# A change to a kernel

A Trainium2 kernel in raw Bass. Each change is traced through the code before it is run; then its result is given, and at the end why.

## The inputs

From the reference program:

~~~python
kernel_name = 'mk_xattn_ffn_d1_seqx_r4_f78b94'
~~~

The reference program's inputs, by name, type and shape:

~~~text
x: float32 [4, 512, 256]
ctx_1024: float32 [4, 1024, 256]
mask_BxS2_ik0: int32 [4, 1024]
L0_xattn_w_q: float32 [256, 256]
L0_xattn_w_k: float32 [256, 256]
L0_xattn_w_v: float32 [256, 256]
L0_xattn_w_o: float32 [256, 256]
L0_ffn_ln1_weight: float32 [256]
L0_ffn_ln1_bias: float32 [256]
L0_ffn_ln2_weight: float32 [256]
L0_ffn_ln2_bias: float32 [256]
L0_ffn_qkv_weight: float32 [384, 256]
L0_ffn_proj_weight: float32 [256, 256]
L0_ffn_router_weight: float32 [8, 256]
L0_ffn_moe_w1: float32 [8, 256, 512]
L0_ffn_moe_w2: float32 [8, 512, 256]
~~~

## The kernel

This version passes the check below. Parts that the changes do not touch are left out, as marked.

~~~python
import numpy as np
import collections
import concourse.bass as bass
from concourse import mybir
from contextlib import ExitStack
F32 = mybir.dt.float32
F32R = mybir.dt.float32r
BF16 = mybir.dt.bfloat16
I32 = mybir.dt.int32
U32 = mybir.dt.uint32
ALU = mybir.AluOpType
ACT = mybir.ActivationFunctionType
AX = mybir.AxisListType
P = 128
B, SQ, SK, D = 4, 512, 1024, 256
H, DK = 16, 16
KC = D // P
QT, KT = SQ // P, SK // P
NT = B * QT
# ... lines 20 to 32 left out
def attention_order():
    def maxes(quad):
        return [("max", quad, hp, qt, kh) for hp in range(2) for qt in range(QT) for kh in range(2)] + [("nm", quad), ("mxt", quad)]
    before = [("rate", 0), ("xn", 0), ("w", "q"), ("c", 0, 1), ("w", "k"), ("xT", 0), ("k", 0, 1, 0), ("k", 0, 1, 1), ("rope", 0, 1), ("c", 0, 0),
# ... lines 37 to 58 left out
    def place(time):
# ... lines 60 to 62 left out
        first, last = when(max(8 * (quad - 1) - LEAD, 0)), when(8 * quad - LEAD)
# ... lines 64 to 78 left out
    after = [("moments", 0), ("out", QUADS - 1), ("oT", B - 1), ("oP", B - 1, 0), ("oP", B - 1, 1)]
    order = before + [j for now in steps for what, j in now if what in ("job", "finish")] + after
    index = {j: n for n, j in enumerate(order)}
    assert len(index) == len(timed) + len(before) + len(after)
    for b in range(1, B):
        assert index[("xT", b)] < index[("out", 4 * (b - 1))]
        assert b < 2 or index[("oT", b - 2)] < index[("xn", b)] and index[("oP", b - 2, 1)] < index[("xT", b)]
        assert index[("q", b, 1)] < index.get(("oT", b - 1), len(order))
        assert all(index[("v", b - 1, g, 1)] < index[("c", b, g)] for g in range(2))
    return order, index, before, steps, after
def cross_attention(nc, ctx, io, xt, wide, narrow, values, ident, mv1, split_dram):
    order, index, before, group_steps, after = attention_order()
    def sb(name, shape, dt=F32):
        return ctx.enter_context(nc.sbuf_tensor(name, shape, dt))
    def sem(name):
        return ctx.enter_context(nc.semaphore(name))
# ... lines 95 to 99 left out
    keep = [sb(f"keep{i}", [P, 512]) for i in range(2)]
    stats = sb("stats", [P, NT, 6])
# ... lines 102 to 104 left out
    rstd = sb("rstd", [P, NT])
# ... lines 106 to 125 left out
    ones = outT[0:2, :]
# ... lines 127 to 132 left out
    x_in = [sem(f"x_in{b}") for b in range(B)]
    w_in = {w: sem(f"w{w}_in") for w in "qkvo"}
    ident_in, mask_in = sem("ident_in"), sem("mask_in")
    tab_in = [sem(f"tab_in{i}") for i in range(2)]
    c_in, first_in, quad_in = sem("c_in"), sem("first_in"), sem("quad_in")
    ones_set, ones_in, mask_set = sem("ones_set"), sem("ones_in"), sem("mask_set")
    shut_out = [sem(f"shut_out{b}") for b in range(B)]
    keep_in = [sem(f"keep_in{i}") for i in range(2)]
    stack_in = [sem(f"stack_in{i}") for i in range(3)]
    split_in, split_out = [[sem(f"split_{n}{i}") for i in range(3)] for n in ("in", "out")]
    maxrow_in = [sem(f"maxrow_in{i}") for i in range(2)]
    turned_out = [sem(f"turned_out{i}") for i in range(3)]
    values_prepared = sem("values_prepared")
    var_set, std_set = sem("var_set"), sem("std_set")
    dve_step, pool_step = sem("dve_step"), sem("pool_step")
    pe_done, dve_done, act_done, pool_done = sem("pe_done"), sem("dve_done"), sem("act_done"), sem("pool_done")
    score_ready, exp_done, pv_done, outT_set = sem("score_ready"), sem("exp_done"), sem("pv_done"), sem("outT_set")
# ... lines 150 to 173 left out
    for now in group_steps:
# ... lines 175 to 178 left out
    def by_pe(j):
        return pe_done, pe_no[j]
    def by_act(j):
        return act_done, act_no[j]
# ... lines 183 to 195 left out
        return by_act(j) if in_ring(j) and not (j[0] in ("q", "k") and turned_by_dve(j)) else by_dve(j)
# ... lines 197 to 213 left out
    def kept(j):
# ... lines 215 to 354 left out
    def _(pool):
        steps = [0]
        def step(ins):
            steps[0] += 1
            ins.then_inc(pool_step, 1)
        def settle():
            pool.wait_ge(pool_step, steps[0])
# ... lines 362 to 371 left out
        for j in order:
# ... lines 373 to 384 left out
            else:
                b, part = j[1:]
# ... lines 387 to 397 left out
        def fetch(n):
            src, chunks, cols, _ = pieces[n]
# ... lines 400 to 420 left out
    def _(act):
        def load_weight(w):
            act.dma_start(wraw[w], io["w" + w].rearrange("(k p) n -> p k n", p=P)).then_inc(w_in[w], 16)
        load_weight("q")
        load_weight("k")
        act.dma_start(ident[:, :], io["ident"]).then_inc(ident_in, 16)
        for w in "vo":
            load_weight(w)
        def job(j):
            kind = j[0]
            if kind == "rate":
                tiles = slice(0, QT) if j[1] == 0 else slice(QT, NT)
# ... lines 433 to 436 left out
            if kind == "w":
                act.wait_ge(w_in[j[1]], 16)
                nc.scalar.activation(w_hi[j[1]][:, :, :], wraw[j[1]], ACT.Copy).then_inc(act_done, 1)
                return
            act.wait_ge(*by_pe(j))
            slot = slot_of(j)
            if kind in ("xT", "oT"):
# ... lines 444 to 446 left out
                dst, src = xT_hi[:, :, :], slot[:, :, :]
            elif kind in ("q", "k"):
                b, part, eo = (j[1], 2, j[2]) if kind == "q" else j[1:]
# ... lines 450 to 452 left out
                dst, src = turn_a[set_of(b, part)][:, eo, :], slot
            elif kind == "v":
# ... lines 455 to 460 left out
                dst, src = vaug[b % 2][:, kt:kt + 2, :, 0:DK], slot.rearrange("p (k h d) -> p k h d", k=2, h=H)
            else:
# ... lines 463 to 465 left out
                dst, src = mxp[:, :], slot[0:8, :]
            nc.scalar.activation(dst, src, ACT.Copy).then_inc(act_done, 1)
        def exponential(n):
# ... lines 469 to 471 left out
            nc.scalar.activation(probs[:, n % NP, :], narrow[ring_no["score", n] % 3][:, :], ACT.Exp, scale=DK ** -0.5).then_inc(exp_done, 1)
        def take_out(quad):
            act.wait_ge(pv_done, 8 * (quad + 1))
            if quad >= 1:
                act.wait_ge(*by_pe(("out", quad - 1)))
            nc.scalar.activation(outT[:, :], values[:, :], ACT.Copy).then_inc(outT_set, 1)
        for j in before:
            job(j)
        act.wait_ge(ones_in, 12 * 16)
        act.wait_ge(*sets_stored(("rope", 0, 2)))
        for w in ("v", "o"):
            act.wait_ge(*by_pool(("w", w)))
        for now in group_steps:
            for what, j in now:
                if what == "score":
                    exponential(j)
                elif what == "weigh" and j % 8 == 7:
                    take_out(j // 8)
                elif what in ("job", "finish"):
                    job(j)
        take_out(QUADS - 1)
        for j in after:
            job(j)
    @block.vector
    def _(dve):
        steps = [0]
        def step(ins):
            steps[0] += 1
            ins.then_inc(dve_step, 1)
        def settle():
            dve.wait_ge(dve_step, steps[0])
# ... lines 503 to 520 left out
        for j in order:
# ... lines 522 to 565 left out
            elif kind == "rope":
                b, part = j[1:]
# ... lines 568 to 617 left out
    def _(pe):
        pe.wait_ge(ident_in, 16)
        def product(out, left, right, part=None):
# ... lines 621 to 713 left out
        def score(n):
# ... lines 715 to 721 left out
            nc.tensor.matmul(narrow[ring_no["score", n] % 3][:, :], kst[u % 3][r:r + R_ALL, h, P * kt:P * kt + P],
                             qst[u % 3][r:r + R_ALL, h, :], start=True, stop=True).then_inc(score_ready, 1)
# ... lines 724 to 739 left out
        for now in group_steps:
# ... lines 741 to 754 left out
E_, F, EH = 8, 512, 4
FC = F // P
REP = H // EH
QKV = D + 2 * EH * DK
LEAST = -3.4028234663852886e38
# ... lines 760 to 770 stand in the diff
        needs[item] = [i for i in after if i[1] >= 0]
    for j in range(QT):
        add(("first", j), ("rates", 0), ("T", j - 1, KC - 1))
        add(("keep", j), ("rates", 0), ("res", j - 2), ("n2", j - 2), ("qkvout", j, B - 1))
        for k in range(KC):
            add(("T", j, k), ("first", j), ("Thi", j, 0) if k else ("Thi", j - 1, KC - 1))
            add(("Thi", j, k), ("T", j, k), ("qkv", j - 1, B - 1), ("Tlo", j - 1, k))
# ... lines 778 to 784 stand in the diff
            add(("qkvout", j, s), ("qkv", j, s), ("mix", j - 2, B - 1), ("v0", j - 2))
# ... lines 786 to 795 left out
        add(("shares", j), ("exps", j))
        add(("res", j), ("hadd", j, 1), ("hadd", j, 0))
# ... lines 798 to 810 stand in the diff
        ready = [i for i in needs if i not in ended and all(n in ended for n in needs[i])]
        def begin(i):
            return max([free[work[i[0]][0]]] + [ended[n] + 0.25 for n in needs[i]])
        item = min(ready, key=lambda i: (begin(i), i[1]))
        engine, cost = work[item[0]]
        free[engine] = ended[item] = begin(item) + cost
        order.append((begin_of(ended, item, cost), item))
# ... lines 818 to 824 stand in the diff
    def sb(name, shape, dt=F32):
        return ctx.enter_context(nc.sbuf_tensor(name, shape, dt))
# ... lines 827 to 837 stand in the diff
    stats = sb("stats2", [P, B, 6])
# ... lines 839 to 868 stand in the diff
    proj_bank = narrow[2]
    router_bank, rank_bank, total_bank = values[:, 0:B * E_], values[:, B * E_:2 * B * E_], values[:, 2 * B * E_:2 * B * E_ + E_]
    xv = xt[:, :, :].rearrange("p (s t) d -> p s t d", s=B)
# ... lines 872 to 884 stand in the diff
            if item[0] in kinds:
# ... lines 886 to 889 left out
    def by_pe(*item):
        return pe_done, pe_no[item]
    def by_act(*item):
        return act_done, act_no[item]
    def by_dve(*item):
        return dve_done, dve_no[item]
    def shared(j, s, a):
# ... lines 897 to 902 stand in the diff
    @block.sync
    def _(sp):
        def load_expert(e):
            for i, (hi, lo) in enumerate((w1, w2)):
                for n, dst in enumerate((hi, lo)):
                    sp.dma_start(dst[:, e, :, :].rearrange("p k n -> p (k n)").bitcast(F32), split_dram[("w1", "w2")[i]][e][n]).then_inc(expert_in, 16)
        sp.dma_start(lncol[:, :, :], io["lncol"]).then_inc(first_in, 16)
# ... lines 910 to 936 stand in the diff
    @block.gpsimd
    def _(pool):
        sum_rows = out.rearrange("(s t p) d -> t p s d", s=B, p=P)
        for item in order:
            if item[0] == "res":
                j = item[1]
                pool.wait_ge(*by_dve("hadd", j, 0))
                pool.wait_ge(*by_dve("hadd", j, 1))
                pool.wait_ge(x_out, 16 * QT)
                pool.dma_start(sum_rows[j], hs[j % 2][:, :, :], accum_op=ALU.add).then_inc(sum_out[j], 16)
# ... lines 947 to 957 stand in the diff
            kind = item[0]
            if kind == "root":
                j, r = item[1:]
                act.wait_ge(*by_dve(("moments", "again", "stats")[r], j))
                if r < 2:
                    nc.scalar.activation(std1[:, :, :], var1[:, :, :], ACT.Sqrt).then_inc(act_done, 1)
                else:
                    nc.scalar.activation(std[:, :], varc[:, :], ACT.Sqrt).then_inc(act_done, 1)
            elif kind == "first":
                j = item[1]
                act.wait_ge(*by_dve("rates", 0))
                if j > 0:
                    act.wait_ge(*by_pe("T", j - 1, KC - 1))
# ... lines 971 to 999 left out
            elif kind == "Ahi":
                j, c = item[1:]
                act.wait_ge(*by_pe("ao", j, B - 1))
                if j > 0:
                    act.wait_ge(*by_pe("proj", j - 1, B - 1))
                nc.scalar.activation(aT_hi[:, c, :], ao_banks[c], ACT.Copy).then_inc(act_done, 1)
            elif kind == "keep":
                j = item[1]
                if j > 1:
                    act.wait_ge(*by_act("n2", j - 2))
# ... lines 1010 to 1012 left out
                last.then_inc(act_done, 1)
# ... lines 1014 to 1031 stand in the diff
    @block.vector
    def _(dve):
        steps = [0]
        def step(ins):
            steps[0] += 1
            ins.then_inc(dve_step, 1)
        def settle():
            dve.wait_ge(dve_step, steps[0])
# ... lines 1040 to 1048 left out
        for item in order:
# ... lines 1050 to 1084 left out
            elif kind == "score":
                j, s = item[1:]
                part = prod[:, SLOT[s]:SLOT[s] + s + 1, :]
# ... lines 1088 to 1130 left out
            elif kind == "rn":
                j = item[1]
                dve.wait_ge(*by_act("root", j, 2))
                if j > 0:
                    dve.wait_ge(*by_act("n2", j - 1))
# ... lines 1136 to 1141 stand in the diff
                lv = router_bank.rearrange("p (s e) -> p s e", e=E_)
                step(nc.vector.tensor_reduce(lmax[:, :], lv, axis=AX.X, op=ALU.max))
                settle()
                last = nc.vector.tensor_tensor(logits[:, :, :], lv, per_tile(lmax[:, :]), ALU.subtract)
            elif kind == "gates":
# ... lines 1147 to 1153 stand in the diff
                    step(nc.vector.max(best[:, s, :], logits[:, s, :]))
# ... lines 1155 to 1162 left out
            elif kind == "place":
# ... lines 1164 to 1167 left out
                dve.wait_ge(*by_pe("rank", j))
# ... lines 1169 to 1175 stand in the diff
                step(nc.vector.tensor_tensor(base[(j + 1) % 2][:, :], base[j % 2][:, :], total_bank, ALU.add))
                settle()
# ... lines 1178 to 1184 stand in the diff
        step(nc.vector.tensor_copy(tiles_i[:, :], tiles_f[:, :]))
        settle()
        step(nc.vector.tensor_scalar(tiles_i[:, :], tiles_i[:, :], 7, None, ALU.arith_shift_right))
# ... lines 1188 to 1210 stand in the diff
        def product(dst, hi, lo, cols, w_hi, w_lo):
# ... lines 1212 to 1215 left out
        def token_tile(s):
            return slice(P * s, P * s + P)
        for item in order:
# ... lines 1219 to 1221 left out
            j = item[1]
# ... lines 1223 to 1233 stand in the diff
                pe.wait_ge(small_in[0], 32)
                if (j, s) >= (0, 2):
                    pe.wait_ge(*by_act("qkvout", j - (s < 2), (s + 2) % B))
                last = product(qkv_banks[s % 2], yT_hi, yT_lo, token_tile(s), qkvw_hi, qkvw_lo)
            elif kind == "ao":
                s = item[2]
                pe.wait_ge(*(by_dve("mix", j, s) if s > 0 else by_act("v0", j)))
                if j > 0:
                    pe.wait_ge(*by_dve("Alo", j - 1, KC - 1))
# ... lines 1243 to 1245 left out
            elif kind == "proj":
# ... lines 1247 to 1249 left out
                if (j, s) >= (0, 2):
                    pe.wait_ge(*by_dve("hadd", j - (s < 2), 1 - s // 2))
                last = product(proj_bank[:, D * (s % 2):D * (s % 2) + D], aT_hi, aT_lo, token_tile(s), projw_hi, projw_lo)
            elif kind == "router":
                pe.wait_ge(*by_act("full2", j, KC - 1))
                pe.wait_ge(router_in, 16)
                if j > 0:
                    pe.wait_ge(*by_dve("place", j - 1))
                for s in range(B):
                    for k in range(KC):
                        last = nc.tensor.matmul(router_bank[:, E_ * s:E_ * s + E_], full2[:, k, token_tile(s)], router[:, k, :], start=k == 0, stop=k == KC - 1)
# ... lines 1261 to 1284 stand in the diff
    hT_hi, hT_lo = ([sb(f"h_{n}{i}", [P, FC, P], F32R) for i in range(2)] for n in ("hi", "lo"))
    res = [sb(f"res{i}", [P, D]) for i in range(SLOTS)]
    y_banks = [wide[0][:, i, 0:D].rearrange("p (k t) -> p k t", k=KC) for i in range(2)]
# ... lines 1288 to 1331 stand in the diff
            act.wait_ge(y_turned, n + 1)
# ... lines 1333 to 1355 left out
                split_y(n + 1)
# ... lines 1357 to 1362 stand in the diff
        def split_h(n):
            dve.wait_ge(h_hi_set, n + 1)
# ... lines 1365 to 1379 stand in the diff
        weigh(TILES - 1)
# ... lines 1381 to 1387 stand in the diff
                last = nc.tensor.transpose(y_banks[n % 2][:, k, :], y[n % SLOTS][:, P * k:P * k + P], ident[:, :])
            last.then_inc(y_turned, 1)
# ... lines 1390 to 1417 left out
        experts = {0: load(0)}
# ... lines 1419 to 1427 left out
def tables():
# ... lines 1429 to 1431 left out
    turn = np.stack([c, s], axis=1).reshape(P, 2, 2, 512).transpose(0, 2, 1, 3)
# ... lines 1433 to 1445 stand in the diff
        wide = [ctx.enter_context(nc.psum_tensor(f"wide{i}", [P, 2, 512], F32)) for i in range(2)]
        narrow = [ctx.enter_context(nc.psum_tensor(f"narrow{i}", [P, 512], F32)) for i in range(3)]
        values = ctx.enter_context(nc.psum_tensor("values", [P, 512], F32))
        ident = ctx.enter_context(nc.sbuf_tensor("ident", [P, P], F32))
        mv1 = ctx.enter_context(nc.sbuf_tensor("mv1", [P, QT, B, 2], F32))
# ... lines 1451 to 1468 stand in the diff
    a = {k: np.asarray(v) for k, v in inputs.items()}
    T = np.ascontiguousarray
    arrays = {
# ... lines 1472 to 1481 left out
        "lncol": T(np.stack([a["L0_ffn_ln1_weight"], a["L0_ffn_ln1_bias"], a["L0_ffn_ln2_weight"],
# ... lines 1483 to 1489 stand in the diff
    r = _run(nc, [{"in_" + n: v for n, v in arrays.items()}], core_ids=[0])
    return r.results[0]["out"].reshape(B, SQ, D)
~~~

## The check

Each version is built for the chip and then run in the instruction-level simulator with its race detector on. The run must end, and the outputs must be finite and agree with the reference within bounds. A version can fail by a data race, a semaphore race, a deadlock, NaN or inf, wrong values, a read of memory that it has not written, or a refusal by the build. The simulator fills memory that was never written with NaN and refuses most reads of bytes that still belong to an earlier tile.

## Change 1, to the kernel above

~~~diff
--- before.py
+++ after.py
@@ -760,11 +760,13 @@
 TOKENS = B * SQ
 TILES = 2 * TOKENS // P + E_ - 1
 ROWS = (E_ - 1) * TOKENS + TILES * P
+WIDE = D + 2
+FAR = 1 << 24
 def second_block_order():
     work = {"moments": ("DVE", 2.2), "root": ("ACT", 0.3), "again": ("DVE", 0.8), "rates": ("DVE", 0.8), "first": ("ACT", 2.1), "T": ("PE", 0.7), "Thi": ("ACT", 1.3), "Tlo": ("DVE", 0.7),
             "qkv": ("PE", 1.3), "qkvout": ("ACT", 0.5), "score": ("DVE", 2.0), "top": ("DVE", 0.9), "exps": ("ACT", 0.6), "shares": ("DVE", 1.4), "v0": ("ACT", 0.4), "mix": ("DVE", 1.2),
             "ao": ("PE", 1.6), "Ahi": ("ACT", 0.6), "Alo": ("DVE", 0.7), "keep": ("ACT", 2.1), "proj": ("PE", 1.0), "hadd": ("DVE", 0.7), "res": ("POOL", 1.0),
-            "stats": ("DVE", 2.1), "rn": ("DVE", 0.4), "n2": ("ACT", 2.1), "T2": ("PE", 0.7), "full2": ("ACT", 0.7), "router": ("PE", 1.3), "lsub": ("DVE", 0.5),
+            "stats": ("DVE", 2.1), "rn": ("DVE", 0.4), "n2": ("ACT", 2.1), "twin": ("DVE", 0.8), "T2": ("PE", 0.7), "full2": ("ACT", 0.7), "router": ("PE", 1.3), "lsub": ("DVE", 0.5),
             "rexp": ("ACT", 0.4), "gates": ("DVE", 2.0), "rank": ("PE", 0.8), "place": ("DVE", 1.5), "scatter": ("POOL", 8.5)}
     needs = {("moments", 0): [], ("root", 0, 0): [("moments", 0)], ("again", 0): [("root", 0, 0)], ("root", 0, 1): [("again", 0)], ("rates", 0): [("root", 0, 1)]}
     def add(item, *after):
@@ -778,7 +780,7 @@
             add(("Tlo", j, k), ("Thi", j, k))
             add(("Ahi", j, k), ("ao", j, B - 1), ("proj", j - 1, B - 1))
             add(("Alo", j, k), ("Ahi", j, k))
-            add(("T2", j, k), ("n2", j), ("full2", j, 0) if k else ("full2", j - 1, KC - 1))
+            add(("T2", j, k), ("n2", j), (("Thi", j, 1) if j == QT - 1 else ("full2", j, 0)) if k else ("full2", j - 1, KC - 1))
             add(("full2", j, k), ("T2", j, k), ("router", j - 1))
         for s in range(B):
             add(("qkv", j, s), ("Tlo", j, KC - 1), ("qkvout", j - (s < 2), (s + 2) % B))
@@ -798,13 +800,14 @@
         add(("stats", j), ("hadd", j, 1), ("hadd", j, 0), ("rn", j - 1))
         add(("root", j, 2), ("stats", j))
         add(("rn", j), ("root", j, 2), ("n2", j - 1))
-        add(("n2", j), ("rn", j), ("T2", j - 1, KC - 1))
+        add(("n2", j), ("rn", j), ("scatter", j - 2))
+        add(("twin", j), ("n2", j))
         add(("router", j), ("full2", j, 0), ("full2", j, KC - 1), ("lsub", j - 1), ("place", j - 1))
         add(("lsub", j), ("router", j), ("place", j - 1))
         add(("rexp", j), ("lsub", j))
         add(("gates", j), ("rexp", j))
         add(("rank", j), ("gates", j))
-        add(("place", j), ("rank", j))
+        add(("place", j), ("rank", j), ("twin", j))
         add(("scatter", j), ("place", j), ("scatter", j - 1))
     free, ended, order = collections.Counter(), {}, []
     while len(ended) < len(needs):
@@ -818,7 +821,7 @@
     return [item for _, item in sorted(order, key=lambda x: x[0])]
 def begin_of(ended, item, cost):
     return ended[item] - cost
-def second_block(nc, ctx, io, xt, wide, narrow, values, w1, w2, split_dram, ident, lncol, mv1, y_dram, meta_dram, out, table):
+def second_block(nc, ctx, io, xt, wide, narrow, values, w1, w2, split_dram, ident, lncol, mv1, list_dram, out, table, keep, far):
     order = second_block_order()
     index = {item: n for n, item in enumerate(order)}
     (w1_hi, w1_lo), (w2_hi, w2_lo) = w1, w2
@@ -827,11 +830,13 @@
     def sem(name):
         return ctx.enter_context(nc.semaphore(name))
     router = sb("router", [P, KC, E_])
-    qkvw_hi, qkvw_lo = sb("qkvw_hi", [P, KC, QKV], F32R), sb("qkvw_lo", [P, KC, QKV], F32R)
-    projw_hi, projw_lo = sb("projw_hi", [P, KC, D], F32R), sb("projw_lo", [P, KC, D], F32R)
-    below, every = sb("below", [P, P]), sb("every", [P, 1])
+    qkvw_hi = w2_hi[:, E_ - 1, :, :].rearrange("p f d -> p (f d)")[:, 0:KC * QKV].rearrange("p (k n) -> p k n", k=KC)
+    qkvw_lo = w2_lo[:, E_ - 1, :, :].rearrange("p f d -> p (f d)")[:, 0:KC * QKV].rearrange("p (k n) -> p k n", k=KC)
+    projw_hi, projw_lo = w2_hi[:, E_ - 2, 0:KC, :], w2_lo[:, E_ - 2, 0:KC, :]
+    below, every = sb("below", [P, P], BF16), sb("every", [P, P], BF16)
     iota = sb("iota", [P, E_])
-    steps39, upto = sb("steps39", [1, TILES]), sb("upto", [1, E_, E_])
+    steps39, upto = sb("steps39", [P, TILES]), sb("upto", [P, E_, E_])
+    lane = sb("lane", [P, 1])
     var1, std1 = sb("var1", [P, QT, B]), sb("std1", [P, QT, B])
     rate1, rate2 = sb("rate1", [P, QT, B]), sb("rate2", [P, QT, B])
     shift1, shift2 = sb("shift1", [P, QT, B]), sb("shift2", [P, QT, B])
@@ -839,30 +844,31 @@
     mv = sb("mv2", [P, B, 2])
     varc, std, rstd, shift = (sb(n, [P, B]) for n in ("varc2", "std2", "rstd2", "shift2c"))
     hs = [sb(f"h{i}", [P, B, D]) for i in range(2)]
-    norm, n2 = sb("norm", [P, B, D]), sb("n2", [P, B, D])
+    norm = sb("norm", [P, B, D])
+    lists = [sb(f"lists{i}", [P, 2, B, WIDE]) for i in range(2)]
     full, full2 = sb("full", [P, KC, 512]), sb("full2", [P, KC, 512])
     yT_hi, yT_lo = w1_hi[:, E_ - 2, :, :], w1_lo[:, E_ - 2, :, :]
     aT_hi, aT_lo = w1_hi[:, E_ - 1, :, :], w1_lo[:, E_ - 1, :, :]
     qkvs = [sb(f"qkv{i}", [P, B, QKV]) for i in range(2)]
     SLOT = (0, 1, 3, 6)
     prod = sb("prod", [P, 10, D])
-    stats1 = n2[:, 0, 0:QT * 6].rearrange("p (t n) -> p t n", n=6)
+    stats1 = norm[:, 0, 0:QT * 6].rearrange("p (t n) -> p t n", n=6)
     sc, share = sb("sc", [P, B, B, H]), sb("share", [P, B - 1, B, H])
     top, den = sb("top", [P, B - 1, H]), sb("den", [P, B - 1, H])
     logits = sb("logits", [P, B, E_])
     lmax, gsum = sb("lmax", [P, B]), sb("gsum", [P, B])
     best = sb("best", [P, B, 8])
     which = sb("which", [P, B, 8], U32)
-    chosen, both = sb("chosen", [P, 2, B, E_]), sb("both", [P, B, E_])
+    chosen, both = sb("chosen", [P, 2, B, E_]), sb("both", [P, B, E_], BF16)
     base = [sb(f"base{i}", [P, E_]) for i in range(2)]
     pos, posf = sb("pos", [P, B, E_]), sb("posf", [P, 2, B])
     rows_to = sb("rows_to", [P, QT, 2, B], U32)
-    meta = sb("meta", [P, QT, 2, B, 2], U32)
-    many = sb("many", [1, E_])
-    tiles_i, tiles_f, ends = sb("tiles_i", [1, E_], I32), sb("tiles_f", [1, E_]), sb("ends", [1, E_])
-    before = prod[0:1, 0:2, :].rearrange("p s d -> p (s d)")[:, 0:TILES * (E_ - 1)].rearrange("p (n e) -> p n e", e=E_ - 1)
-    stride = sb("stride", [1, E_ - 1])
-    found = prod[0:1, 3, 0:2 * TILES].rearrange("p (r n) -> p r n", r=2)
+    tokid = sb("tokid", [P, QT, 2, B], U32)
+    many = sb("many", [P, E_])
+    tiles_i, tiles_f, ends = sb("tiles_i", [P, E_], I32), sb("tiles_f", [P, E_]), sb("ends", [P, E_])
+    before, farther, shorter = (prod[:, i:i + 2, :].rearrange("p s d -> p (s d)")[:, 0:TILES * (E_ - 1)].rearrange("p (n e) -> p n e", e=E_ - 1) for i in (0, 2, 4))
+    stride, fewer = sb("stride", [P, E_ - 1]), sb("fewer", [P, E_ - 1])
+    found, past = prod[:, 6, 0:2 * TILES].rearrange("p (r n) -> p r n", r=2), prod[:, 7, 0:TILES]
     T_bank, T2_bank = narrow[0:2]
     qkv_banks = [wide[0][:, i, 0:QKV] for i in range(2)]
     ao_banks = [wide[1][:, i, :] for i in range(2)]
@@ -872,13 +878,13 @@
     pe_done, act_done, dve_done = sem("pe_done2"), sem("act_done2"), sem("dve_done2")
     dve_step = sem("dve_step2")
     first_in, const_in, router_in, small_in = sem("lncol_in"), sem("const_in2"), sem("router_in"), [sem("wqkv_in"), sem("wproj_in")]
-    expert_in, y_out, x_out, pad_out = sem("expert_in"), sem("y_out"), sem("x_out"), sem("pad_out")
+    expert_in, x_out = sem("expert_in"), sem("x_out")
     sum_out = [sem(f"sum_out{j}") for j in range(QT)]
     scattered = [sem(f"scattered{j}") for j in range(QT)]
     table_set = sem("table_set")
     ON_PE = ("T", "qkv", "ao", "proj", "T2", "router", "rank")
     ON_ACT = ("root", "first", "Thi", "qkvout", "exps", "v0", "Ahi", "keep", "n2", "full2", "rexp")
-    ON_DVE = ("moments", "again", "rates", "Tlo", "score", "top", "shares", "mix", "Alo", "hadd", "stats", "rn", "lsub", "gates", "place")
+    ON_DVE = ("moments", "again", "rates", "Tlo", "score", "top", "shares", "mix", "Alo", "hadd", "stats", "rn", "lsub", "gates", "place", "twin")
     def counted(kinds):
         n, out = 0, {}
         for item in order:
@@ -897,6 +903,8 @@
         return qkvs[j % 2][:, s, a:a + EH * DK].rearrange("p (g r d) -> p g r d", g=EH, r=1).to_broadcast([P, EH, REP, DK])
     def value(j, s):
         return shared(j, s, D + EH * DK)
+    def turned_bank(j, k):
+        return T_bank if (j, k) == (QT - 1, 1) else T2_bank
     def by_group(a):
         return a.rearrange("p (g r d) -> p g r d", g=EH, r=REP)
     block = ctx.enter_context(nc.Block())
@@ -910,27 +918,20 @@
         for i, (name, hi, lo) in enumerate((("wqkv", qkvw_hi, qkvw_lo), ("wproj", projw_hi, projw_lo))):
             for n, dst in enumerate((hi, lo)):
                 sp.dma_start(dst[:, :, :].rearrange("p k n -> p (k n)").bitcast(F32), split_dram[name][n]).then_inc(small_in[i], 16)
-        for tile, name in ((iota, "iota"), (base[0], "region"), (below, "below"), (every, "every"), (steps39, "steps39")):
+        for tile, name in ((iota, "iota"), (base[0], "region"), (below.bitcast(mybir.dt.uint16), "below"), (every.bitcast(mybir.dt.uint16), "every"), (steps39, "steps39"), (lane, "lane")):
             sp.dma_start(tile[:, :], io[name]).then_inc(const_in, 16)
-        sp.dma_start(meta[:, :, :, :, :], io["metaid"]).then_inc(const_in, 16)
+        sp.dma_start(tokid[:, :, :, :], io["tokid"]).then_inc(const_in, 16)
         sp.dma_start(upto[:, :, :], io["upto"]).then_inc(const_in, 16)
         sp.dma_start(router[:, :, :], io["router"].rearrange("(k p) n -> p k n", p=P)).then_inc(router_in, 16)
         sum_rows = out.rearrange("(s t p) d -> t p s d", s=B, p=P)
-        y_rows = y_dram.rearrange("(s t p) d -> t p s d", s=B, p=P)
         for j in range(QT):
             sp.dma_start(sum_rows[j], xv[:, :, j, :]).then_inc(x_out, 16)
-        sp.dma_start(meta_dram.rearrange("(a b) c -> a (b c)", b=P), io["padrows"].rearrange("(a b) c -> a (b c)", b=P)).then_inc(pad_out, 16)
         for e in range(E_ - 2):
             load_expert(e)
-        for j in range(QT):
-            if j == QT - 1:
-                sp.wait_ge(*by_pe("proj", j, B - 1))
-                for e in range(E_ - 2, E_):
-                    load_expert(e)
-            sp.wait_ge(*by_act("n2", j))
-            sp.dma_start(y_rows[j], n2[:, :, :]).then_inc(y_out, 16)
+        sp.wait_ge(*by_pe("proj", QT - 1, B - 1))
+        for e in range(E_ - 2, E_):
+            load_expert(e)
         sp.wait_ge(expert_in, 64 * E_)
-        sp.wait_ge(y_out, 16 * QT)
         for j in range(QT):
             sp.wait_ge(sum_out[j], 16)
             sp.wait_ge(scattered[j], 16 * 8)
@@ -947,11 +948,10 @@
             elif item[0] == "scatter":
                 j = item[1]
                 pool.wait_ge(*by_dve("place", j))
-                pool.wait_ge(pad_out, 16)
                 for i in range(2):
                     for s in range(B):
-                        pool.indirect_dma_start(meta_dram, bass.IndirectOffsetOnAxis(rows_to[:, j, i, s:s + 1], 0),
-                                                meta[:, j, i, s, :], None).then_inc(scattered[j], 16)
+                        pool.indirect_dma_start(list_dram, bass.IndirectOffsetOnAxis(rows_to[:, j, i, s:s + 1], 0),
+                                                lists[j % 2][:, i, s, :], None).then_inc(scattered[j], 16)
     @block.scalar
     def _(act):
         for item in order:
@@ -1014,18 +1014,18 @@
             elif kind == "n2":
                 j = item[1]
                 act.wait_ge(*by_dve("rn", j))
-                if j > 0:
-                    act.wait_ge(*by_pe("T2", j - 1, KC - 1))
-                    act.wait_ge(y_out, 16 * j)
+                if j > 1:
+                    act.wait_ge(*by_pe("T2", j - 2, KC - 1))
+                    act.wait_ge(scattered[j - 2], 16 * 8)
                 for s in range(B):
-                    last = nc.scalar.activation(n2[:, s, :], hs[j % 2][:, s, :], ACT.Identity, scale=rstd[:, s:s + 1], bias=shift[:, s:s + 1])
+                    last = nc.scalar.activation(lists[j % 2][:, 0, s, 0:D], hs[j % 2][:, s, :], ACT.Identity, scale=rstd[:, s:s + 1], bias=shift[:, s:s + 1])
                 last.then_inc(act_done, 1)
             elif kind == "full2":
                 j, k = item[1:]
                 act.wait_ge(*by_pe("T2", j, k))
                 if j > 0:
                     act.wait_ge(*by_pe("router", j - 1))
-                nc.scalar.activation(full2[:, k, :], T2_bank[:, :], ACT.Identity, scale=lncol[:, 2, k:k + 1], bias=lncol[:, 3, k:k + 1]).then_inc(act_done, 1)
+                nc.scalar.activation(full2[:, k, :], turned_bank(j, k)[:, :], ACT.Identity, scale=lncol[:, 2, k:k + 1], bias=lncol[:, 3, k:k + 1]).then_inc(act_done, 1)
             elif kind == "rexp":
                 act.wait_ge(*by_dve("lsub", item[1]))
                 nc.scalar.activation(logits[:, :, :], logits[:, :, :], ACT.Exp).then_inc(act_done, 1)
@@ -1136,6 +1136,15 @@
                 step(nc.vector.reciprocal(rstd[:, :], std[:, :]))
                 settle()
                 last = nc.vector.scalar_tensor_tensor(out=shift[:, :], in0=mv[:, :, 0], scalar=-1.0, in1=rstd[:, :], op0=ALU.mult, op1=ALU.mult)
+            elif kind == "twin":
+                j = item[1]
+                dve.wait_ge(*by_act("n2", j))
+                if j == 0:
+                    dve.wait_ge(const_in, 16 * 8)
+                if j > 1:
+                    dve.wait_ge(scattered[j - 2], 16 * 8)
+                step(nc.vector.tensor_copy(lists[j % 2][:, :, :, D].bitcast(U32), tokid[:, j, :, :]))
+                last = nc.vector.tensor_copy(lists[j % 2][:, 1, :, 0:D], lists[j % 2][:, 0, :, 0:D])
             elif kind == "lsub":
                 j = item[1]
                 dve.wait_ge(*by_pe("router", j))
@@ -1147,7 +1156,7 @@
                 j = item[1]
                 dve.wait_ge(*by_act("rexp", j))
                 if j == 0:
-                    dve.wait_ge(const_in, 16 * 7)
+                    dve.wait_ge(const_in, 16 * 8)
                 else:
                     dve.wait_ge(*by_pe("rank", j - 1))
                 for s in range(B):
@@ -1169,7 +1178,7 @@
                 step(nc.vector.tensor_tensor(pos[:, :, :], rank_bank.rearrange("p (s e) -> p s e", e=E_), over_tiles(base[j % 2][:, :]), ALU.add))
                 settle()
                 step(nc.vector.tensor_tensor(chosen[:, :, :, :], chosen[:, :, :, :], pos[:, :, :].unsqueeze(1).to_broadcast([P, 2, B, E_]), ALU.mult))
-                step(nc.vector.tensor_tensor(meta[:, j, :, :, 1].bitcast(F32), best[:, :, 0:2].rearrange("p s i -> p i s"),
+                step(nc.vector.tensor_tensor(lists[j % 2][:, :, :, D + 1], best[:, :, 0:2].rearrange("p s i -> p i s"),
                                              lmax[:, :].unsqueeze(1).to_broadcast([P, 2, B]), ALU.mult))
                 settle()
                 step(nc.vector.tensor_reduce(posf[:, :, :], chosen[:, :, :, :], axis=AX.X, op=ALU.add))
@@ -1178,7 +1187,7 @@
                 last = nc.vector.tensor_copy(rows_to[:, j, :, :], posf[:, :, :])
             last.then_inc(dve_done, 1)
         dve.wait_ge(dve_done, own)
-        step(nc.vector.scalar_tensor_tensor(out=many[:, :], in0=iota[0:1, :], scalar=-1.0 * TOKENS, in1=base[QT % 2][0:1, :], op0=ALU.mult, op1=ALU.add))
+        step(nc.vector.scalar_tensor_tensor(out=many[:, :], in0=iota[:, :], scalar=-1.0 * TOKENS, in1=base[QT % 2][:, :], op0=ALU.mult, op1=ALU.add))
         settle()
         step(nc.vector.tensor_scalar_add(tiles_f[:, :], many[:, :], P - 1.0))
         settle()
@@ -1188,23 +1197,33 @@
         settle()
         step(nc.vector.tensor_copy(tiles_f[:, :], tiles_i[:, :]))
         settle()
-        step(nc.vector.tensor_tensor(upto[:, :, :], upto[:, :, :], tiles_f[:, :].unsqueeze(1).to_broadcast([1, E_, E_]), ALU.mult))
+        step(nc.vector.tensor_tensor(upto[:, :, :], upto[:, :, :], tiles_f[:, :].unsqueeze(1).to_broadcast([P, E_, E_]), ALU.mult))
         settle()
         step(nc.vector.tensor_reduce(ends[:, :], upto[:, :, :], axis=AX.X, op=ALU.add))
+        step(nc.vector.tensor_tensor(fewer[:, :], many[:, 0:E_ - 1], many[:, 1:E_], ALU.subtract))
         step(nc.vector.tensor_scalar(stride[:, :], tiles_f[:, 0:E_ - 1], -1.0 * P, 1.0 * TOKENS, ALU.mult, ALU.add))
         settle()
-        step(nc.vector.tensor_tensor(before[:, :, :], steps39[:, :].unsqueeze(2).to_broadcast([1, TILES, E_ - 1]),
-                                     ends[:, 0:E_ - 1].unsqueeze(1).to_broadcast([1, TILES, E_ - 1]), ALU.is_ge))
-        settle()
+        step(nc.vector.tensor_tensor(before[:, :, :], steps39[:, :].unsqueeze(2).to_broadcast([P, TILES, E_ - 1]),
+                                     ends[:, 0:E_ - 1].unsqueeze(1).to_broadcast([P, TILES, E_ - 1]), ALU.is_ge))
+        step(nc.vector.scalar_tensor_tensor(out=fewer[:, :], in0=tiles_f[:, 0:E_ - 1], scalar=-1.0 * P, in1=fewer[:, :], op0=ALU.mult, op1=ALU.add))
+        settle()
+        step(nc.vector.tensor_tensor(farther[:, :, :], before[:, :, :], stride[:, :].unsqueeze(1).to_broadcast([P, TILES, E_ - 1]), ALU.mult))
+        step(nc.vector.tensor_tensor(shorter[:, :, :], before[:, :, :], fewer[:, :].unsqueeze(1).to_broadcast([P, TILES, E_ - 1]), ALU.mult))
         step(nc.vector.tensor_reduce(found[:, 0, :], before[:, :, :], axis=AX.X, op=ALU.add))
         settle()
-        step(nc.vector.tensor_tensor(before[:, :, :], before[:, :, :], stride[:, :].unsqueeze(1).to_broadcast([1, TILES, E_ - 1]), ALU.mult))
-        settle()
-        step(nc.vector.tensor_reduce(found[:, 1, :], before[:, :, :], axis=AX.X, op=ALU.add))
+        step(nc.vector.tensor_reduce(found[:, 1, :], farther[:, :, :], axis=AX.X, op=ALU.add))
+        step(nc.vector.tensor_reduce(past[:, :], shorter[:, :, :], axis=AX.X, op=ALU.add))
         settle()
         step(nc.vector.scalar_tensor_tensor(out=found[:, 1, :], in0=steps39[:, :], scalar=1.0 * P, in1=found[:, 1, :], op0=ALU.mult, op1=ALU.add))
-        settle()
-        nc.vector.tensor_copy(table[:, :, :], found[:, :, :]).then_inc(table_set, 1)
+        step(nc.vector.scalar_tensor_tensor(out=past[:, :], in0=steps39[:, :], scalar=1.0 * P, in1=past[:, :], op0=ALU.mult, op1=ALU.add))
+        step(nc.vector.tensor_tensor(lane[:, :], lane[:, :], many[:, 0:1], ALU.subtract))
+        settle()
+        nc.vector.tensor_copy(table[:, :, :], found[0:1, :, :]).then_inc(table_set, 1)
+        step(nc.vector.tensor_scalar(past[:, :], past[:, :], lane[:, 0:1], None, ALU.add))
+        settle()
+        step(nc.vector.tensor_scalar(keep[:, :], past[:, :], 0.0, -1.0, ALU.is_lt, ALU.mult))
+        step(nc.vector.tensor_scalar(far[:, :], past[:, :], 0.0, 1.0 * FAR, ALU.is_ge, ALU.mult))
+        settle()
         dve.wait_ge(table_set, 1)
     @block.tensor
     def _(pe):
@@ -1223,11 +1242,14 @@
             if kind in ("T", "T2"):
                 k = item[2]
                 pe.wait_ge(*by_act("first" if kind == "T" else "n2", j))
-                if (j, k) > (0, 0):
+                bank = T_bank if kind == "T" else turned_bank(j, k)
+                if kind == "T2" and (j, k) == (QT - 1, 1):
+                    pe.wait_ge(*by_act("Thi", j, 1))
+                elif (j, k) > (0, 0):
                     pe.wait_ge(*by_act("Thi" if kind == "T" else "full2", j - (k == 0), KC - 1 if k == 0 else 0))
-                src = norm if kind == "T" else n2
                 for s in range(B):
-                    last = nc.tensor.transpose((T_bank if kind == "T" else T2_bank)[:, token_tile(s)], src[:, s, P * k:P * k + P], ident[:, :])
+                    src = norm[:, s, :] if kind == "T" else lists[j % 2][:, 0, s, 0:D]
+                    last = nc.tensor.transpose(bank[:, token_tile(s)], src[:, P * k:P * k + P], ident[:, :])
             elif kind == "qkv":
                 s = item[2]
                 pe.wait_ge(*by_dve("Tlo", j, KC - 1))
@@ -1261,24 +1283,22 @@
             else:
                 pe.wait_ge(*by_dve("gates", j))
                 chosen_by = both[:, :, :].rearrange("p s e -> p (s e)")
-                ones = every[:, :].to_broadcast([P, P])
+                ones = every[:, :]
                 nc.tensor.matmul(rank_bank, below[:, :], chosen_by, start=True, stop=False)
                 for d in range(1, B):
                     nc.tensor.matmul(rank_bank[:, E_ * d:], ones, chosen_by[:, 0:E_ * (B - d)], start=False, stop=d == B - 1)
                 for s in range(B):
                     last = nc.tensor.matmul(total_bank, ones, both[:, s, :], start=s == 0, stop=s == B - 1)
             last.then_inc(pe_done, 1)
-AHEAD = 4
 SLOTS = 6
-LISTS = 12
-def experts_block(nc, ctx, wide, narrow, values, w1, w2, ident, lncol, y_dram, meta_dram, out, table):
+def experts_block(nc, ctx, wide, narrow, values, w1, w2, ident, lncol, list_dram, out, table, keep, far):
     (w1_hi, w1_lo), (w2_hi, w2_lo) = w1, w2
     def sb(name, shape, dt=F32):
         return ctx.enter_context(nc.sbuf_tensor(name, shape, dt))
     def sem(name):
         return ctx.enter_context(nc.semaphore(name))
-    row = [sb(f"row{i}", [P, 2], U32) for i in range(LISTS)]
-    y = [sb(f"y{i}", [P, D]) for i in range(SLOTS)]
+    y = [sb(f"y{i}", [P, WIDE]) for i in range(SLOTS)]
+    token = [sb(f"token{i}", [P, 1], U32) for i in range(SLOTS)]
     yT = [sb(f"y_full{i}", [P, KC, P]) for i in range(2)]
     yT_hi, yT_lo = ([sb(f"y_{n}{i}", [P, KC, P], F32R) for i in range(2)] for n in ("hi", "lo"))
     act_out = [sb(f"gelu{i}", [P, F]) for i in range(2)]
@@ -1288,44 +1308,27 @@
     up_banks = [wide[1][:, i, :] for i in range(2)]
     h_banks = [narrow[i][:, :].rearrange("p (f t) -> p f t", f=FC) for i in range(2)]
     down_banks = [narrow[2][:, 0:D], values[:, 0:D]]
-    blank = sem("blank")
-    row_in = [sem(f"row_in{i}") for i in range(LISTS)]
     y_in = [sem(f"y_in{i}") for i in range(SLOTS)]
     y_turned, up_done, h_turned, down_done = sem("y_turned"), sem("up_done"), sem("h_turned"), sem("down_done")
     y_hi_set, y_lo_set, gelu_set, h_hi_set, h_lo_set, res_set = (sem(n) for n in ("y_hi_set", "y_lo_set", "gelu_set", "h_hi_set", "h_lo_set", "res_set"))
-    added = sem("added")
+    added, kept, token_set = sem("added"), sem("kept"), sem("token_set")
     block = ctx.enter_context(nc.Block())
     @block.sync
     def _(sp):
         for n in range(TILES):
             start = sp.value_load(table[0:1, 1, n:n + 1], min_val=0, max_val=ROWS - P)
-            if n >= LISTS:
-                sp.wait_ge(added, 16 * (n - LISTS + 1))
-            sp.dma_start(row[n % LISTS][:, :], meta_dram[bass.ds(start, P), :]).then_inc(row_in[n % LISTS], 16)
+            if n >= SLOTS:
+                sp.wait_ge(res_set, n - SLOTS + 1)
+            sp.dma_start(y[n % SLOTS][:, :], list_dram[bass.ds(start, P), :]).then_inc(y_in[n % SLOTS], 16)
         sp.wait_ge(added, 16 * TILES)
     @block.gpsimd
     def _(pool):
-        for i in range(SLOTS):
-            nc.gpsimd.memset(y[i][:, :], 0.0).then_inc(blank, 1)
-        pool.wait_ge(blank, SLOTS)
-        def gather(n):
-            pool.wait_ge(row_in[n % LISTS], 16 * (n // LISTS + 1))
-            if n >= SLOTS:
-                pool.wait_ge(y_turned, n - SLOTS + 1)
-            pool.indirect_dma_start(y[n % SLOTS][:, :], None, y_dram, bass.IndirectOffsetOnAxis(row[n % LISTS][:, 0:1], 0),
-                                    bounds_check=TOKENS - 1, oob_is_err=False).then_inc(y_in[n % SLOTS], 16)
-        def add(n):
+        for n in range(TILES):
             pool.wait_ge(res_set, n + 1)
             if n > 0:
                 pool.wait_ge(added, 16 * n)
-            pool.indirect_dma_start(out, bass.IndirectOffsetOnAxis(row[n % LISTS][:, 0:1], 0), res[n % SLOTS][:, :], None,
+            pool.indirect_dma_start(out, bass.IndirectOffsetOnAxis(token[n % SLOTS][:, 0:1], 0), res[n % SLOTS][:, :], None,
                                     bounds_check=TOKENS - 1, oob_is_err=False, compute_op=ALU.add).then_inc(added, 16)
-        for n in range(AHEAD):
-            gather(n)
-        for n in range(TILES):
-            if n + AHEAD < TILES:
-                gather(n + AHEAD)
-            add(n)
     @block.scalar
     def _(act):
         def split_y(n):
@@ -1357,6 +1360,13 @@
         split_h(TILES - 1)
     @block.vector
     def _(dve):
+        def mask(n):
+            dve.wait_ge(y_in[n % SLOTS], 16 * (n // SLOTS + 1))
+            nc.vector.tensor_tensor(y[n % SLOTS][:, :].bitcast(I32), y[n % SLOTS][:, :].bitcast(I32), keep[:, n:n + 1].to_broadcast([P, WIDE]), ALU.bitwise_and).then_inc(kept, 1)
+            if n >= SLOTS:
+                dve.wait_ge(added, 16 * (n - SLOTS + 1))
+            dve.wait_ge(kept, n + 1)
+            nc.vector.tensor_tensor(token[n % SLOTS][:, :], y[n % SLOTS][:, D:D + 1].bitcast(U32), far[:, n:n + 1], ALU.bitwise_or).then_inc(token_set, 1)
         def split_y(n):
             dve.wait_ge(y_hi_set, n + 1)
             nc.vector.tensor_tensor(yT_lo[n % 2][:, :, :], yT[n % 2][:, :, :], yT_hi[n % 2][:, :, :].bitcast(F32), ALU.subtract).then_inc(y_lo_set, 1)
@@ -1365,15 +1375,20 @@
             nc.vector.tensor_tensor(hT_lo[n % 2][:, :, :], h_banks[n % 2], hT_hi[n % 2][:, :, :].bitcast(F32), ALU.subtract).then_inc(h_lo_set, 1)
         def weigh(n):
             dve.wait_ge(down_done, n + 1)
+            dve.wait_ge(token_set, n + 1)
             if n >= SLOTS:
                 dve.wait_ge(added, 16 * (n - SLOTS + 1))
-            nc.vector.tensor_scalar(res[n % SLOTS][:, :], down_banks[n % 2], row[n % LISTS][:, 1:2].bitcast(F32), None, ALU.mult).then_inc(res_set, 1)
+            nc.vector.tensor_scalar(res[n % SLOTS][:, :], down_banks[n % 2], y[n % SLOTS][:, D + 1:D + 2], None, ALU.mult).then_inc(res_set, 1)
+        mask(0)
+        mask(1)
         split_y(0)
         for n in range(TILES):
             if n > 0:
                 split_h(n - 1)
             if n + 1 < TILES:
                 split_y(n + 1)
+            if n + 2 < TILES:
+                mask(n + 2)
             if n > 0:
                 weigh(n - 1)
         split_h(TILES - 1)
@@ -1381,7 +1396,7 @@
     @block.tensor
     def _(pe):
         def turn_y(n):
-            pe.wait_ge(y_in[n % SLOTS], 16 * (n // SLOTS + 1))
+            pe.wait_ge(kept, n + 1)
             if n >= 2:
                 pe.wait_ge(y_lo_set, n - 1)
             for k in range(KC):
@@ -1433,13 +1448,12 @@
     rows = np.arange(P, dtype=np.float32)
     experts = np.arange(E_, dtype=np.float32)
     token = np.arange(P)[:, None, None] + P * np.arange(QT)[None, :, None] + SQ * np.arange(B)[None, None, :]
-    meta = np.zeros((P, QT, 2, B, 2), dtype=np.uint32)
-    meta[:, :, :, :, 0] = token[:, :, None, :]
-    unused = np.stack([np.full(ROWS, TOKENS), np.zeros(ROWS, dtype=np.int64)], axis=1)
+    tokid = np.broadcast_to(token[:, :, None, :], (P, QT, 2, B)).astype(np.uint32)
+    one = np.uint16(0x3F80)
     return {"tab": np.ascontiguousarray(turn), "ident": np.eye(P, dtype=np.float32), "iota": np.tile(experts, (P, 1)),
-            "region": np.tile(TOKENS * experts, (P, 1)), "below": (rows[:, None] < rows[None, :]).astype(np.float32),
-            "every": np.ones((P, 1), dtype=np.float32), "metaid": meta, "steps39": np.arange(TILES, dtype=np.float32)[None, :],
-            "upto": (experts[None, :, None] >= experts[None, None, :]).astype(np.float32), "padrows": unused.astype(np.uint32)}
+            "region": np.tile(TOKENS * experts, (P, 1)), "below": np.where(rows[:, None] < rows[None, :], one, np.uint16(0)),
+            "every": np.full((P, P), one), "tokid": np.ascontiguousarray(tokid), "steps39": np.tile(np.arange(TILES, dtype=np.float32), (P, 1)), "lane": rows[:, None],
+            "upto": np.tile((experts[None, :, None] >= experts[None, None, :]).astype(np.float32), (P, 1, 1))}
 def program(nc, io, out):
     with ExitStack() as ctx:
         xt = ctx.enter_context(nc.sbuf_tensor("xt", [P, NT, D], F32))
@@ -1451,18 +1465,19 @@
         split_dram = {n: [nc.dram_tensor(f"{n}_{half}", [P, size], F32, kind="Internal").ap() for half in ("hi", "lo")] for n, size in (("wqkv", KC * QKV), ("wproj", KC * D))}
         for n in ("w1", "w2"):
             split_dram[n] = [[nc.dram_tensor(f"{n}_{half}{e}", [P, KC * F], F32, kind="Internal").ap() for half in ("hi", "lo")] for e in range(E_)]
-        y_dram = nc.dram_tensor("y_rows", [TOKENS, D], F32, kind="Internal").ap()
-        meta_dram = nc.dram_tensor("meta_rows", [ROWS, 2], U32, kind="Internal").ap()
+        list_dram = nc.dram_tensor("list_rows", [ROWS, WIDE], F32, kind="Internal").ap()
         with ExitStack() as part:
             cross_attention(nc, part, io, xt, wide, narrow, values, ident, mv1, split_dram)
         w1 = [ctx.enter_context(nc.sbuf_tensor(f"w1_{n}", [P, E_, KC, F], F32R)) for n in ("hi", "lo")]
         w2 = [ctx.enter_context(nc.sbuf_tensor(f"w2_{n}", [P, E_, FC, D], F32R)) for n in ("hi", "lo")]
         table = ctx.enter_context(nc.sbuf_tensor("table", [1, 2, TILES], I32))
+        keep = ctx.enter_context(nc.sbuf_tensor("keep", [P, TILES], I32))
+        far = ctx.enter_context(nc.sbuf_tensor("far", [P, TILES], U32))
         lncol = ctx.enter_context(nc.sbuf_tensor("lncol", [P, 4, KC], F32))
         with ExitStack() as part:
-            second_block(nc, part, io, xt, wide, narrow, values, w1, w2, split_dram, ident, lncol, mv1, y_dram, meta_dram, out, table)
+            second_block(nc, part, io, xt, wide, narrow, values, w1, w2, split_dram, ident, lncol, mv1, list_dram, out, table, keep, far)
         with ExitStack() as part:
-            experts_block(nc, part, wide, narrow, values, w1, w2, ident, lncol, y_dram, meta_dram, out, table)
+            experts_block(nc, part, wide, narrow, values, w1, w2, ident, lncol, list_dram, out, table, keep, far)
 def kernel(**inputs):
     import concourse.bacc as _bacc
     from concourse.bass_utils import run_bass_kernel_spmd as _run
@@ -1483,7 +1498,7 @@
                              a["L0_ffn_ln2_bias"]]).reshape(4, KC, P).transpose(2, 0, 1)),
         **tables(),
     }
-    nc = _bacc.Bacc("TRN2", target_bir_lowering=False, num_devices=1)
+    nc = _bacc.Bacc("TRN2", target_bir_lowering=False, num_devices=1, dynamic_dma_scratch_size=8192)
     io = {n: nc.dram_tensor("in_" + n, v.shape, mybir.dt.from_np(v.dtype), kind="ExternalInput").ap() for n, v in arrays.items()}
     out = nc.dram_tensor("out", (B * SQ, D), F32, kind="ExternalOutput").ap()
     program(nc, io, out)
~~~

### Trace

1. Hunks in order.
- `WIDE = 258`, `FAR = 1 << 24`; work item "twin" on DVE.
- Needs: T2(3,1) after Thi(3,1); n2(j) after scatter(j-2); twin after n2; place after twin.
- Signatures: `list_dram`, `keep`, `far` replace `y_dram`, `meta_dram`.
- SBUF: qkvw and projw become views of w2 experts 7 and 6; `below`, `every`, `both` become BF16; `steps39`, `upto`, `many`, `tiles_*`, `ends`, `stride` get 128 partitions; `lane`, `lists`, `tokid`, `fewer` appear; `stats1` moves to `norm`; scratch views lie in `prod`.
- SP: eight const loads, no pad store, no y stores. Pool scatters 258-wide rows from `lists`.
- ACT n2 writes `lists`; full2 reads `turned_bank`. DVE gets twin, and a tail that makes `keep` and `far`. PE T2 uses `turned_bank`.
- Experts block: SP loads y directly from `list_dram`; DVE `mask(n)`; semaphores `kept`, `token_set`; the gather is gone.
- Tables become uint16 and tiled; dynamic DMA scratch is 8192.

2. Scheduler. Is every new wait covered by an edge? n2(j) waits T2(j-2,1) and `scattered[j-2]`; its edge is scatter(j-2), which comes after place, rank, gates, rexp, lsub, router, full2, T2. twin(j) waits n2(j) and `scattered[j-2]`, both implied. T2(3,1) waits Thi(3,1), an edge. Each engine follows one simulated order, so none of these new waits closes a cycle.

3. Weight views. One w2 expert holds 4 * 256 = 1024 elements; qkvw needs 2 * 384 = 768 and projw 2 * 256 = 512. Both fit. Does an expert load overwrite them early? The early loop covers e = 0..5. Experts 6 and 7 wait `by_pe("proj", QT - 1, B - 1)`, the last proj, behind qkv and ao in PE order. Closed.

4. T_bank reuse. T2(3,1) writes T_bank after Thi(3,1). Might Tlo(3,1) still read the bank? T(j+1,0) already overwrites T_bank on Thi(j,1) alone, and the `full` SBUF tile exists beside it; the Tlo body is left out. The scheduler edge for T also names only Thi, so the bank's printed protection is the same. full2(3,1) reads T_bank after T2(3,1), and no later T exists. T2(3,0) waits full2(2,1) for T2_bank.

5. `lists` slots. j = 0 and 1 use fresh slots. At j = 2, n2 overwrites slot 0's half 0. Readers of the old data: T2(0,*), waited; twin(0) on DVE, finished before place(0), on which scatter(0) waited; the scatter DMAs, all 8 * 16 = 128 counted. twin(2) writes column D and half 1 after `scattered[0]` reaches 128. place writes column D+1 after twin in DVE order. j = 3 repeats this on slot 1. Every byte of the 258 columns is written before the scatter: 0:D by n2 and twin, D by `tokid`, D+1 by place. Pool's wait on place covers ACT's n2 through twin. The twin copies write disjoint columns, so no settle is missing between them.

6. Constants. The loads are iota, base0, below, every, steps39, lane, tokid, upto: eight, so 16 * 8 = 128 matches both waits. twin(0) may run before gates(0), and it has its own wait. `below` is loaded as uint16 0x3F80, the BF16 pattern of 1. Whether the handle offers `.bitcast` before slicing is not settled by a printed line, a small refusal risk.

7. Rank matmuls: both operands BF16, PSUM fp32; 0/1 products sum exactly. `every` [128,128] gives totals on all partitions, as the old broadcast did. The instruction that writes `both` is left out; an add of two 0/1 masks would be exact.

8. `stats1` in `norm`: "first" writes `norm` only after rates(0), the last of moments, again, rates. Closed.

9. Tail arithmetic. fewer[e] = many[e] - many[e+1] - 128*tiles[e]. Summed over experts before E it is many[0] - many[E] - 128*tb. past = 128n + that sum + lane - many[0] = 128(n - tb) + lane - many[E]. That is negative exactly for a filled row. Tiles beyond the last used one stay with expert 7 and give past >= 0. keep is -1 or 0, far is 0 or 16777216, exact in fp32. Start maximum is 7*2048 + 38*128 = ROWS - P, inside.
Scratch: `before`, `farther`, `shorter` take 39*7 = 273 of 512 each in prod 0:2, 2:4, 4:6; found 78 in prod 6; past 39 in prod 7. No overlap. Each dependent pair has a settle: fewer is rewritten after one and read after the next; lane likewise; the last settle covers keep and far. Older users of prod finished before the last hadd, which `dve.wait_ge(dve_done, own)` covers.

10. Experts, SP and mask. y slot n%6 is reloaded after res_set reaches n-5, thus after weigh(n-6), the last reader of y; weigh also waited token_set, and down_done lies behind PE's turn. For n = 6: res_set >= 1, weigh(0) done. DVE order: mask(0), mask(1), split_y(0); trip 0 mask(2); trip 1 mask(3), weigh(0); trip 4 runs mask(6) with weigh(0..2) already issued, so SP can load tile 6. mask(6) needs added >= 16, which Pool gives after res_set 1. Trip 36 does mask(38); mask(39) is skipped. No cycle.

11. PE waits `kept`, n+1, incremented only by DVE in order. The token write waits the old add's completion; its read of y waits kept. Pool's res_set wait implies token_set. Adds stay serialized by `added`.

12. Unwritten rows. The pad store is gone, so a tile's rows beyond many[E] in `list_dram` were never written and hold NaN bits. Does one reach arithmetic? SP only copies them; the first compute read is `bitcast(I32)` with bitwise_and. The Trainium skill states that bit-vector mode passes raw bits, so AND with 0 gives 0 for all 258 columns. Token becomes 0 | FAR = 16777216, above TOKENS-1, and skipped. The weight is 0 and the product is finite. Filled rows AND with -1, unchanged, small denormal token ids included. What remains is whether the simulator objects to the F32 DMA that moves the NaN rows; no printed line decides that.

13. Space. Correction to the element count: WIDE = D + 2 = 258. lists cost 2 * 2*4*258*4 = 16512 bytes. Persistent tiles come to about 148.8 KB, the second block to about 65 KB: near 213.5 KB in all. Bytes: persistent 16384 + 512 + 128 + 131072 + 312 + 156 + 156 + 32 = 148752. Block: hs 8192, norm 4096, lists 16512, full pair 8192, qkvs 12288, prod 10240 = 59520; sc, share, top, den 2176; constants and router 1024; the rest about 1976; sum 64696. Total 213448. With 8192 scratch the limit is about 221,000, so it fits; with 16384 it would be about 212,800 and would not. That explains the scratch change. Padding of small tiles to 32 bytes would add about 150 bytes, still inside the margin of about 7.6 KB.

14. Smaller scratch against Pool's DMAs: res moves 512 rows of 1 KiB, the scatters 128 rows each. The Trainium skill warns that too many descriptors for the carveout can hang, but gives no count for 8 KiB. Risk open, not shown.

15. Weighing. All new orderings close. The riskiest access is SP's load of never-written `list_dram` rows, neutralised by `ALU.bitwise_and` with `keep` before any float use. Residual risks are an objection to that DMA, the handle bitcast, and the halved scratch. The forecast is a pass.

Verdict before the run: it passes the check (chance of passing: 70 in 100).

### Result

The version produced NaN or inf.

~~~text
NonfiniteError: list_rows has 19092 nan elements, 57.8125%
~~~

## Trying a fix

Step 12 left this open: `list_rows` is read where nothing wrote it. A load covers 128 * 258 = 33024 elements; 19092 is 74 rows of 258, 57.8125%. The removed pad store must return at `WIDE` columns, before any scatter, because counts are unknown when the kernel is built.

~~~diff
--- before.py
+++ after.py
@@ -763,4 +763,6 @@
 WIDE = D + 2
 FAR = 1 << 24
+PAD = 4 * P
+PADS = (ROWS + PAD - 1) // PAD
 def second_block_order():
     work = {"moments": ("DVE", 2.2), "root": ("ACT", 0.3), "again": ("DVE", 0.8), "rates": ("DVE", 0.8), "first": ("ACT", 2.1), "T": ("PE", 0.7), "Thi": ("ACT", 1.3), "Tlo": ("DVE", 0.7),
@@ -879,5 +881,5 @@
     dve_step = sem("dve_step2")
     first_in, const_in, router_in, small_in = sem("lncol_in"), sem("const_in2"), sem("router_in"), [sem("wqkv_in"), sem("wproj_in")]
-    expert_in, x_out = sem("expert_in"), sem("x_out")
+    expert_in, x_out, pad_out = sem("expert_in"), sem("x_out"), sem("pad_out")
     sum_out = [sem(f"sum_out{j}") for j in range(QT)]
     scattered = [sem(f"scattered{j}") for j in range(QT)]
@@ -927,4 +929,7 @@
         for j in range(QT):
             sp.dma_start(sum_rows[j], xv[:, :, j, :]).then_inc(x_out, 16)
+        for i in range(PADS):
+            size = min(PAD, ROWS - PAD * i)
+            sp.dma_start(list_dram[PAD * i:PAD * i + size, :], io["padrows"][0:size, :]).then_inc(pad_out, 16)
         for e in range(E_ - 2):
             load_expert(e)
@@ -949,4 +954,5 @@
                 j = item[1]
                 pool.wait_ge(*by_dve("place", j))
+                pool.wait_ge(pad_out, 16 * PADS)
                 for i in range(2):
                     for s in range(B):
@@ -1454,5 +1460,6 @@
             "region": np.tile(TOKENS * experts, (P, 1)), "below": np.where(rows[:, None] < rows[None, :], one, np.uint16(0)),
             "every": np.full((P, P), one), "tokid": np.ascontiguousarray(tokid), "steps39": np.tile(np.arange(TILES, dtype=np.float32), (P, 1)), "lane": rows[:, None],
-            "upto": np.tile((experts[None, :, None] >= experts[None, None, :]).astype(np.float32), (P, 1, 1))}
+            "upto": np.tile((experts[None, :, None] >= experts[None, None, :]).astype(np.float32), (P, 1, 1)),
+            "padrows": np.zeros((PAD, WIDE), dtype=np.float32)}
 def program(nc, io, out):
     with ExitStack() as ctx:
~~~

ROWS is 19328, so 37 stores of 512 rows and one of 384 cover `list_rows` exactly, and `pad_out` ends at 608. Pool waits for all of them before its first scatter, and the expert loads follow the scatters, so no row is unwritten or overwritten late. The patch takes one semaphore and no SBUF. The integer masking, unreached so far, and the halved scratch could still hide a second fault. Chance of passing: 82 in 100.

The patched version passed the check.

The run confirms that with every row of `list_rows` stored before the first scatter, the check passes; the patched version was not run on a chip. The patch removes the read of unwritten rows and keeps the merged lists. The masks already discard those rows, so the stores satisfy the check and do not change the outputs. It takes back the removal of the pad store: 38 stores sit ahead of the weight loads of `load_expert` on SP, and scatter 0 waits for all. In the try, "the expert loads follow the scatters" is true only of the list loads in `experts_block`; the weight loads of experts 0 to 5 wait for no scatter. "unreached so far" is unsupported: the refused window held 54 written rows, so `mask` may have run on earlier tiles. No printed line shows another place to mend.

## Why change 1 failed

The check counts a read of unwritten memory as a failure, and a DMA load is such a read, whatever `mask` does with the bytes later. Before the change, the `padrows` store with `pad_out` defined every list row, all 2048 rows of `y_dram` were stored, and the `memset` of each `y` slot covered the lanes that the bounded gather skipped.

The stale bits would not change the results on a chip: the Trainium skill says bit-vector mode passes raw bits, so AND with 0 clears them, and `FAR` sends the token out of bounds.

The trace in hindsight. Step 12 went wrong. It found the exact place, stated that the rows "hold NaN bits", then asked "Does one reach arithmetic?" and wrote "SP only copies them". Of an objection to the F32 DMA it wrote "no printed line decides that", which is false, because the text of the check decides it. Step 15 listed that objection as a residual risk, but called the access "neutralised" and forecast a pass. The assumption was that a copy is not a checked use.

The check's text names a read of memory that the kernel has not written, with no exception for DMA. The diff removes the store that defined the padding rows, while the windows stay 128 rows for any count.

The recounts in steps 9 and 13 hold: the largest start is 19200, and 213448 bytes stand against about 221,000. Step 6's refusal risk did not occur, and the patched version keeps that bitcast. Step 14's halved scratch also stays.

To carry over. When a change drops the store that initialises padding rows of a DRAM list and later loads fixed-size windows from it, count the rows written against the rows read, and treat the DMA load itself as the checked read even if a bitwise mask discards the padding afterwards.
